# Placement in SBUF of the two split buffers `h_hi` and `h_lo` for the layer-0 expert activations

A Trainium2 kernel in raw Bass, reviewed for correctness before it was run.

## The reference

~~~python
import numpy as np
import jax
import jax.numpy as jnp
def _softmax(x, axis=-1):
    return jax.nn.softmax(x, axis=axis)
def _gelu(x):
    return jax.nn.gelu(x, approximate=True)
def _silu(x):
    return jax.nn.silu(x)
def _sigmoid(x):
    return jax.nn.sigmoid(x)
def _layernorm(x, axis=-1, eps=1e-05):
    m = jnp.mean(x, axis=axis, keepdims=True)
    v = jnp.var(x, axis=axis, keepdims=True)
    return (x - m) / jnp.sqrt(v + eps)
def _scatter_add(tgt, idx, src, axis=0):
    return tgt.at[idx].add(src)
def _segment_sum(src, seg, n):
    return jax.ops.segment_sum(src, seg, n)
kernel_name = 'mk_prb_d2_jaxref_r8_1374e3'
def setup_inputs(seed: int=0):
    np.random.seed(seed)
    _w = jnp.asarray
    def _L0_attn_setup():
        import jax, jax.numpy as jnp
        import numpy as np
        DIM = 128
        HEADS = 16
        HEAD_DIM = DIM // HEADS
        ROPE_BASE = 500000.0
        SCALE = HEAD_DIM ** (-0.5)
        def _rope_cos_sin(T, dtype=jnp.float32):
            inv_freq = 1.0 / ROPE_BASE ** (jnp.arange(0, HEAD_DIM, 2, dtype=jnp.float32) / HEAD_DIM)
            t = jnp.arange(T, dtype=jnp.float32)
            freqs = t[:, None] * inv_freq[None, :]
            emb = jnp.concatenate([freqs, freqs], axis=-1)
            return (jnp.cos(emb).astype(dtype), jnp.sin(emb).astype(dtype))
        def _rotate_half(x):
            x1, x2 = jnp.split(x, 2, axis=-1)
            return jnp.concatenate([-x2, x1], axis=-1)
        def _apply_rope(x, cos, sin):
            return x * cos + _rotate_half(x) * sin
        key = jax.random.key(seed)
        k1, k2, k3 = jax.random.split(key, 3)
        B, T = (4, 512)
        x = jax.random.normal(k1, (B, T, DIM), dtype=jnp.float32)
        W_qkv = jax.random.normal(k2, (DIM, 3 * DIM), dtype=jnp.float32) * DIM ** (-0.5)
        W_out = jax.random.normal(k3, (DIM, DIM), dtype=jnp.float32) * DIM ** (-0.5)
        return {'x': x, 'W_qkv': W_qkv, 'W_out': W_out}
    _L0_attn_in = _L0_attn_setup()
    def _L0_ffn_setup():
        import jax, jax.numpy as jnp
        import numpy as np
        H = 128
        I = 64
        E = 64
        G = 8
        TOPK_GROUP = 4
        K = 8
        I_SH = 128
        SCALE = 2.5
        def _route(x, router_w, e_bias):
            T = x.shape[0]
            scores = jax.nn.sigmoid(x.astype(jnp.float32) @ router_w.T.astype(jnp.float32))
            sfc = jax.lax.stop_gradient(scores) + e_bias[None, :]
            group_scores = jax.lax.top_k(sfc.reshape(T, G, E // G), 2)[0].sum(-1)
            _, gidx = jax.lax.top_k(group_scores, TOPK_GROUP)
            gmask = jax.nn.one_hot(gidx, G, dtype=sfc.dtype).sum(1)
            smask = jnp.repeat(gmask, E // G, axis=1)
            masked = jnp.where(smask > 0, sfc, 0.0)
            _, topk_idx = jax.lax.top_k(masked, K)
            w = jnp.take_along_axis(scores, topk_idx, axis=1)
            w = w / (w.sum(-1, keepdims=True) + 1e-20)
            return (topk_idx, w * SCALE)
        key = jax.random.key(seed)
        ks = jax.random.split(key, 9)
        s = 0.02
        return {'hidden_states': jax.random.normal(ks[0], (2, 128, H), jnp.float32), 'router_w': jax.random.normal(ks[1], (E, H), jnp.float32) * s, 'e_bias': jnp.zeros((E,), jnp.float32), 'Wg': jax.random.normal(ks[2], (E, H, I), jnp.float32) * s, 'Wu': jax.random.normal(ks[3], (E, H, I), jnp.float32) * s, 'Wd': jax.random.normal(ks[4], (E, I, H), jnp.float32) * s, 'SWg': jax.random.normal(ks[5], (H, I_SH), jnp.float32) * s, 'SWu': jax.random.normal(ks[6], (H, I_SH), jnp.float32) * s, 'SWd': jax.random.normal(ks[7], (I_SH, H), jnp.float32) * s}
    _L0_ffn_in = _L0_ffn_setup()
    def _L1_attn_setup():
        import jax, jax.numpy as jnp
        import numpy as np
        WINDOW = 4
        TOPK = 8
        key = jax.random.key(seed)
        ks = jax.random.split(key, 14)
        B, N, D = (4, 256, 128)
        s = 0.02
        w = lambda k_, shp: jax.random.normal(k_, shp, jnp.float32) * s
        return {'mu': jax.random.normal(ks[0], (B, N, D), jnp.float32), 'Wq': w(ks[1], (D, D)), 'bq': jnp.zeros((D,), jnp.float32), 'Wk': w(ks[2], (D, D)), 'bk': jnp.zeros((D,), jnp.float32), 'Wv': w(ks[3], (D, D)), 'bv': jnp.zeros((D,), jnp.float32), 'Wm1': w(ks[4], (2 * D, D)), 'bm1': jnp.zeros((D,), jnp.float32), 'Wm2': w(ks[5], (D, D)), 'bm2': jnp.zeros((D,), jnp.float32), 'Wo': w(ks[6], (2 * D, D)), 'bo': jnp.zeros((D,), jnp.float32)}
    _L1_attn_in = _L1_attn_setup()
    def _L1_ffn_setup():
        import jax, jax.numpy as jnp
        import numpy as np
        DIM = 128
        N_EXPERTS = 8
        D_FF = 256
        TOP_K = 2
        key = jax.random.key(seed)
        ks = jax.random.split(key, 5)
        s = 0.02
        return {'x': jax.random.normal(ks[0], (2, 256, DIM), dtype=jnp.float32), 'gate_w': jax.random.normal(ks[1], (N_EXPERTS, DIM), dtype=jnp.float32) * s, 'w1': jax.random.normal(ks[2], (N_EXPERTS, D_FF, DIM), dtype=jnp.float32) * s, 'w2': jax.random.normal(ks[3], (N_EXPERTS, DIM, D_FF), dtype=jnp.float32) * s, 'w3': jax.random.normal(ks[4], (N_EXPERTS, D_FF, DIM), dtype=jnp.float32) * s}
    _L1_ffn_in = _L1_ffn_setup()
    _d = {'L0_attn_x': _L0_attn_in['x'], 'L0_attn_W_qkv': _L0_attn_in['W_qkv'], 'L0_attn_W_out': _L0_attn_in['W_out'], 'L0_ffn_router_w': _L0_ffn_in['router_w'], 'L0_ffn_e_bias': _L0_ffn_in['e_bias'], 'L0_ffn_Wg': _L0_ffn_in['Wg'], 'L0_ffn_Wu': _L0_ffn_in['Wu'], 'L0_ffn_Wd': _L0_ffn_in['Wd'], 'L0_ffn_SWg': _L0_ffn_in['SWg'], 'L0_ffn_SWu': _L0_ffn_in['SWu'], 'L0_ffn_SWd': _L0_ffn_in['SWd'], 'L1_attn_Wq': _L1_attn_in['Wq'], 'L1_attn_bq': _L1_attn_in['bq'], 'L1_attn_Wk': _L1_attn_in['Wk'], 'L1_attn_bk': _L1_attn_in['bk'], 'L1_attn_Wv': _L1_attn_in['Wv'], 'L1_attn_bv': _L1_attn_in['bv'], 'L1_attn_Wm1': _L1_attn_in['Wm1'], 'L1_attn_bm1': _L1_attn_in['bm1'], 'L1_attn_Wm2': _L1_attn_in['Wm2'], 'L1_attn_bm2': _L1_attn_in['bm2'], 'L1_attn_Wo': _L1_attn_in['Wo'], 'L1_attn_bo': _L1_attn_in['bo'], 'L1_ffn_gate_w': _L1_ffn_in['gate_w'], 'L1_ffn_w1': _L1_ffn_in['w1'], 'L1_ffn_w2': _L1_ffn_in['w2'], 'L1_ffn_w3': _L1_ffn_in['w3']}
    _x0 = _d['L0_attn_x']
    _d['L0_attn_x'] = jax.random.normal(jax.random.fold_in(jax.random.key(seed), 1), (32, 256, 128), dtype=_x0.dtype)
    del _x0
    return _d
def reference(L0_attn_x, L0_attn_W_qkv, L0_attn_W_out, L0_ffn_router_w, L0_ffn_e_bias, L0_ffn_Wg, L0_ffn_Wu, L0_ffn_Wd, L0_ffn_SWg, L0_ffn_SWu, L0_ffn_SWd, L1_attn_Wq, L1_attn_bq, L1_attn_Wk, L1_attn_bk, L1_attn_Wv, L1_attn_bv, L1_attn_Wm1, L1_attn_bm1, L1_attn_Wm2, L1_attn_bm2, L1_attn_Wo, L1_attn_bo, L1_ffn_gate_w, L1_ffn_w1, L1_ffn_w2, L1_ffn_w3):
    def _L0_attn_ref(x, W_qkv, W_out):
        import jax, jax.numpy as jnp
        import numpy as np
        DIM = 128
        HEADS = 16
        HEAD_DIM = DIM // HEADS
        ROPE_BASE = 500000.0
        SCALE = HEAD_DIM ** (-0.5)
        def _rope_cos_sin(T, dtype=jnp.float32):
            inv_freq = 1.0 / ROPE_BASE ** (jnp.arange(0, HEAD_DIM, 2, dtype=jnp.float32) / HEAD_DIM)
            t = jnp.arange(T, dtype=jnp.float32)
            freqs = t[:, None] * inv_freq[None, :]
            emb = jnp.concatenate([freqs, freqs], axis=-1)
            return (jnp.cos(emb).astype(dtype), jnp.sin(emb).astype(dtype))
        def _rotate_half(x):
            x1, x2 = jnp.split(x, 2, axis=-1)
            return jnp.concatenate([-x2, x1], axis=-1)
        def _apply_rope(x, cos, sin):
            return x * cos + _rotate_half(x) * sin
        B, T, D = x.shape
        H, hd = (HEADS, HEAD_DIM)
        qkv = (x @ W_qkv).reshape(B, T, 3, H, hd).transpose(2, 0, 3, 1, 4)
        q, k, v = (qkv[0], qkv[1], qkv[2])
        cos, sin = _rope_cos_sin(T, q.dtype)
        q = _apply_rope(q, cos, sin)
        k = _apply_rope(k, cos, sin)
        q_feat = jax.nn.elu(q * SCALE) + 1.0
        k_feat = jax.nn.elu(k) + 1.0
        kv = jnp.einsum('bhtd,bhtv->bhdv', k_feat, v)
        k_sum = k_feat.sum(axis=2)
        denom = jnp.maximum(jnp.einsum('bhtd,bhd->bht', q_feat, k_sum), 1e-06)
        out = jnp.einsum('bhtd,bhdv->bhtv', q_feat, kv) / denom[..., None]
        out = out.transpose(0, 2, 1, 3).reshape(B, T, D)
        return out @ W_out
    def _L0_ffn_ref(hidden_states, router_w, e_bias, Wg, Wu, Wd, SWg, SWu, SWd):
        import jax, jax.numpy as jnp
        import numpy as np
        H = 128
        I = 64
        E = 64
        G = 8
        TOPK_GROUP = 4
        K = 8
        I_SH = 128
        SCALE = 2.5
        def _route(x, router_w, e_bias):
            T = x.shape[0]
            scores = jax.nn.sigmoid(x.astype(jnp.float32) @ router_w.T.astype(jnp.float32))
            sfc = jax.lax.stop_gradient(scores) + e_bias[None, :]
            group_scores = jax.lax.top_k(sfc.reshape(T, G, E // G), 2)[0].sum(-1)
            _, gidx = jax.lax.top_k(group_scores, TOPK_GROUP)
            gmask = jax.nn.one_hot(gidx, G, dtype=sfc.dtype).sum(1)
            smask = jnp.repeat(gmask, E // G, axis=1)
            masked = jnp.where(smask > 0, sfc, 0.0)
            _, topk_idx = jax.lax.top_k(masked, K)
            w = jnp.take_along_axis(scores, topk_idx, axis=1)
            w = w / (w.sum(-1, keepdims=True) + 1e-20)
            return (topk_idx, w * SCALE)
        orig_shape = hidden_states.shape
        x = hidden_states.reshape(-1, orig_shape[-1])
        T = x.shape[0]
        topk_idx, topk_w = _route(x, router_w, e_bias)
        coef = jnp.zeros((T, E), topk_w.dtype).at[jnp.arange(T)[:, None], topk_idx].add(topk_w)
        g = jnp.einsum('th,ehi->tei', x, Wg)
        u = jnp.einsum('th,ehi->tei', x, Wu)
        h = jax.nn.silu(g) * u * coef[:, :, None]
        moe_out = jnp.einsum('tei,eih->th', h, Wd)
        shared = jax.nn.silu(x @ SWg) * (x @ SWu) @ SWd
        return (moe_out + shared).reshape(orig_shape)
    def _L1_attn_ref(mu, Wq, bq, Wk, bk, Wv, bv, Wm1, bm1, Wm2, bm2, Wo, bo):
        import jax, jax.numpy as jnp
        import numpy as np
        WINDOW = 4
        TOPK = 8
        B, N, D = mu.shape
        padded = jnp.pad(mu, ((0, 0), (WINDOW, 0), (0, 0)))
        neighbors = jnp.stack([padded[:, WINDOW - w:WINDOW - w + N, :] for w in range(1, WINDOW + 1)], axis=2)
        self_exp = jnp.broadcast_to(mu[:, :, None, :], neighbors.shape)
        h = jnp.concatenate([self_exp, neighbors], axis=-1)
        h = jax.nn.silu(h @ Wm1 + bm1) @ Wm2 + bm2
        local_msgs = h.mean(axis=2)
        q = mu @ Wq + bq
        k = mu @ Wk + bk
        v = mu @ Wv + bv
        scores = jnp.einsum('bnd,bmd->bnm', q, k) / np.sqrt(D).astype(np.float32)
        causal_mask = jnp.triu(jnp.ones((N, N), dtype=bool), k=1)
        scores = jnp.where(causal_mask[None], -jnp.inf, scores)
        if N > TOPK:
            topk_v, topk_i = jax.lax.top_k(scores, TOPK)
            bi = jnp.arange(B)[:, None, None]
            ni = jnp.arange(N)[None, :, None]
            sparse = jnp.full_like(scores, -jnp.inf).at[bi, ni, topk_i].set(topk_v)
            attn = jax.nn.softmax(sparse, axis=-1)
        else:
            attn = jax.nn.softmax(scores, axis=-1)
        glob = jnp.einsum('bnm,bmd->bnd', attn, v)
        return jnp.concatenate([local_msgs, glob], axis=-1) @ Wo + bo
    def _L1_ffn_ref(x, gate_w, w1, w2, w3):
        import jax, jax.numpy as jnp
        import numpy as np
        DIM = 128
        N_EXPERTS = 8
        D_FF = 256
        TOP_K = 2
        orig_shape = x.shape
        xf = x.reshape(-1, orig_shape[-1])
        scores = jnp.einsum('td,ed->te', xf, gate_w)
        probs = jax.nn.softmax(scores.astype(jnp.float32), axis=-1)
        weights, idx = jax.lax.top_k(probs, TOP_K)
        weights = weights / jnp.sum(weights, axis=-1, keepdims=True)
        weights = weights.astype(x.dtype)
        x1 = jax.nn.silu(jnp.einsum('td,efd->tef', xf, w1))
        x3 = jnp.einsum('td,efd->tef', xf, w3)
        out_all = jnp.einsum('tef,edf->ted', x1 * x3, w2)
        expert_outs = jnp.take_along_axis(out_all, idx[:, :, None], axis=1)
        result = jnp.einsum('tkd,tk->td', expert_outs, weights)
        return result.reshape(orig_shape)
    x = L0_attn_x
    xn = _layernorm(x, axis=-1)
    x = x + _L0_attn_ref(xn, L0_attn_W_qkv, L0_attn_W_out) + _L0_ffn_ref(xn, L0_ffn_router_w, L0_ffn_e_bias, L0_ffn_Wg, L0_ffn_Wu, L0_ffn_Wd, L0_ffn_SWg, L0_ffn_SWu, L0_ffn_SWd)
    xn = _layernorm(x, axis=-1)
    x = x + _L1_attn_ref(xn, L1_attn_Wq, L1_attn_bq, L1_attn_Wk, L1_attn_bk, L1_attn_Wv, L1_attn_bv, L1_attn_Wm1, L1_attn_bm1, L1_attn_Wm2, L1_attn_bm2, L1_attn_Wo, L1_attn_bo) + _L1_ffn_ref(xn, L1_ffn_gate_w, L1_ffn_w1, L1_ffn_w2, L1_ffn_w3)
    return x
_drawn_inputs = setup_inputs
def setup_inputs(seed=0):
    import zlib
    import numpy as np
    out = dict(_drawn_inputs(seed))
    spreads = {'L0_ffn_e_bias': (0.0, 0.8),
     'L1_attn_bq': (0.0, 2.0),
     'L1_attn_bk': (0.0, 2.0),
     'L1_attn_bv': (0.0, 2.0),
     'L1_attn_bm1': (0.0, 2.0),
     'L1_attn_bm2': (0.0, 1.984),
     'L1_attn_bo': (0.0, 0.55)}
    factors = {'L0_ffn_router_w': 8.0,
     'L0_ffn_Wg': 8.0,
     'L0_ffn_Wu': 8.0,
     'L0_ffn_Wd': 8.0,
     'L0_ffn_SWg': 8.0,
     'L0_ffn_SWu': 8.0,
     'L0_ffn_SWd': 8.0,
     'L1_attn_Wq': 23.64,
     'L1_attn_Wk': 19.575,
     'L1_attn_Wv': 16.81,
     'L1_attn_Wm1': 8.0,
     'L1_attn_Wm2': 7.825,
     'L1_ffn_gate_w': 8.0,
     'L1_ffn_w1': 8.0,
     'L1_ffn_w2': 8.0,
     'L1_ffn_w3': 8.0}
    for name, (base, spread) in spreads.items():
        noise = np.random.default_rng([zlib.crc32(name.encode()), seed]).standard_normal(out[name].shape)
        drawn = base * np.exp(spread * noise) if base else spread * noise
        out[name] = jnp.asarray(drawn.astype(out[name].dtype))
    for name, factor in factors.items():
        out[name] = (out[name] * factor).astype(out[name].dtype)
    return out
~~~

## The kernel before

This version passed the check below.

Parts that the change does not touch are left out, as marked.

~~~python
from contextlib import ExitStack
import concourse.bass as bass
import numpy as np
from concourse import mybir
FP32 = mybir.dt.float32
FP32R = mybir.dt.float32r
INT32 = mybir.dt.int32
ALU = mybir.AluOpType
ACT = mybir.ActivationFunctionType
AX = mybir.AxisListType.X
P = 128
SEQ = 256
TOKENS = 32 * SEQ
CHUNK = 512
ROWS = CHUNK // P
SEQS = CHUNK // SEQ
CHUNKS = TOKENS // CHUNK
HEADS, HEAD = 16, 8
ROPE_BASE = 500000.0
EXPERTS0, FF0, GROUPS0, TOP_GROUPS0, TOP0, SCALE0 = 64, 64, 8, 4, 8, 2.5
EXPERTS1, FF1, TOP1 = 8, 256, 2
WINDOW, TOP_KEYS = 4, 8
PAIRS0 = EXPERTS0 * FF0 // P
TILES0 = PAIRS0 + 1
HALVES1 = FF1 // P
PARTS1 = EXPERTS1 * HALVES1
FAR = -1.0e30
CHOSEN = -5.0e29
EPS_LN, EPS_DEN, EPS_W = 1e-5, 1e-6, 1e-20
KEYS = [(0, P), (P, SEQ)]
KEYCOLS = P + SEQ
STAGES_W = 10
DOWN_PART = 8
RING = 4
LAG0, LAG1 = 4, 3
TILES_UNDER_XS, TILES_UNDER_XST, TILES_UNDER_WEIGHTS = 8, 12, 22
HBUFS = 5
HI_BUFS, LO_BUFS, SPLIT_LATE = 1, 1, 3
COEF_TILES = 4
COEF_RING = 3
COEF_LOADS = PAIRS0 // COEF_TILES
TILES = CHUNKS * TILES0
SPARSE = CHUNKS - 1
SPARE1 = EXPERTS1 - 1
BLOCKS1 = TOP1 * SPARSE + SPARE1
REGION = SPARSE * CHUNK
SLOTS = EXPERTS1 * REGION + SPARE1 * CHUNK
SPARSE_UNITS = BLOCKS1 * HALVES1
UNITS1 = SPARSE_UNITS + PARTS1
STEPS = TILES + UNITS1 + 8
ROW1 = P + 2
COMBINE = UNITS1 - 3
COMBINED = STEPS - TILES - COMBINE
KEY0 = 1 << 17
BUFS1 = 5
XPLACES = 8
XBUFS = 3
YRING = 7
ATTENTION0 = [(1, "keys0"), (2, "k_rope"), (4, "q"), (5, "q_copy"), (6, "k_min"), (8, "q_cos"), (9, "q_sin"), (10, "q_min"),
              (12, "feat_exp"), (13, "q_feat"), (14, "k_feat"), (16, "kvsum"), (17, "kvmask"), (19, "num0"), (20, "num1"), (20, "mix0"),
              (24, "mix1"), (26, "mixT")]
FINISH0 = [(4, "yT"), (5, "y_add")]
ROUTE0 = [(0, "stats0"), (2, "norm0"), (4, "xT0"), (5, "x_lo0"), (8, "vr0"), (8, "vr1"), (9, "score"),
          (18, "choice"), (18, "pair4"), (19, "pair2"), (20, "pair1"), (21, "gtop"), (22, "gstrike"), (23, "groups"), (24, "top8"),
          (25, "strike"), (26, "weigh"), (28, "coefT")]
ROUTE0_SECOND = [(at + 2 if at < 10 else at + 1 if at < 14 else at, what) for at, what in ROUTE0]
ROUTE1 = [(5, "stats1"), (7, "norm1"), (8, "xT1"), (9, "x_lo1"), (10, "vl0"), (10, "vl1"), (11, "top1"), (12, "gate_exp"), (23, "softmax"), (30, "select"),
          (31, "prefix"), (39, "rank"), (40, "key"), (41, "first2"), (42, "slot"), (43, "send0"), (45, "send1"), (47, "send2"), (48, "send3"),
          (49, "send4"), (51, "send5"), (53, "send6"), (54, "send7")]
ROUTE1_THEN = [(at, what) for at, what in ROUTE1 if not what.startswith("send")] + [(43 + n, f"send{n}") for n in range(TOP1 * ROWS)]
ROUTE1_LAST = [(5, "stats1"), (7, "norm1"), (8, "xT1"), (9, "x_lo1"), (10, "vl0"), (10, "vl1"), (11, "top1"), (12, "gate_exp"), (14, "softmax"), (15, "select"),
               (16, "prefix"), (17, "rank"), (18, "key"), (19, "first2"), (20, "slot"), (20, "table"), (21, "send0"), (21, "send1"), (22, "send2"), (22, "send3"),
               (23, "send4"), (23, "send5"), (24, "send6"), (24, "send7")]
ROUTE1_DENSE = [(5, "stats1"), (7, "norm1"), (8, "xT1"), (9, "x_lo1"), (10, "vl0"), (10, "vl1"), (11, "top1"), (12, "gate_exp"), (23, "softmax"), (28, "select"),
                (30, "gates"), (33, "gatesT")]
ATTENTION1 = [(10, "q1"), (11, "v1"), (12, "s0"), (13, "s0_mask"), (13, "s1"), (14, "s1_mask"), (15, "top"), (16, "strike0"), (17, "strike1"),
              (18, "attend_exp"), (21, "sum0"), (22, "sum1"), (23, "p0"), (23, "near"), (24, "p1"), (24, "self"), (25, "add1"), (26, "hear1"), (26, "mixa"),
              (26, "add2"), (27, "hear2"), (27, "mixa_add"), (27, "add3"), (28, "hear3"), (28, "add4"), (29, "hear4"), (32, "mixl"), (32, "mixl_add")]
LATE1 = [(3, "near"), (3, "self"), (4, "mixa"), (4, "add1"), (5, "hear1"), (5, "mixa_add"), (5, "add2"), (6, "hear2"), (6, "add3"), (7, "hear3"),
         (7, "add4"), (8, "hear4"), (10, "mixl"), (11, "mixl_add")]
ATTENTION1_UNITS = [(at if what == "v1" else at + 2, what) for at, what in ATTENTION1 if what not in [late for _, late in LATE1]]
ATTENTION1_UNITS += [(SPARSE_UNITS + at, what) for at, what in LATE1]
PREP1 = [(28, "w1"), (29, "fold"), (30, "fold_lo"), (31, "zero")]
FIRST_ROWS = [(-5, "xsT", 0), (-4, "xs_lo", 0), (-3, "xsT", 1), (-2, "xs_lo", 1)]
PROLOGUE = ["stats0", "norm0", "split", "split", "xT0", "split", "x_lo0", "split", "vr0", "vr1", "split", "score", "split", "gate0", "gate1", "q", "q_copy",
            "choice", "pair4", "pair2", "pair1", "gtop", "gstrike", "groups", "top8", "strike", "weigh", "keys0",
            "coefT", "up0", "up1", "split", "split", "k_rope", "split", "k_min", "split"]
TILES_FIRST = 2
SPLITS_BEFORE = PROLOGUE.count("split")
SPLITS_FROM = 4
SPLITS1_FIRST, SPLITS1_EACH = 2, 2
SPLITS1 = [(14, "part0"), (16, "part1")]
EARLY0 = [(1, "q_cos"), (1, "q_sin"), (2, "q_min"), (5, "feat_exp"), (7, "q_feat"), (8, "k_feat"), (10, "kvsum"), (11, "kvmask"), (12, "num0"), (13, "num1"), (13, "mix0"),
          (14, "mix1"), (16, "mixT")]
TAKES = {"xT0": "x_lo0", "vr0": "score", "vr1": "score", "coefT": "coefT", "keys0": "keys0",
         "q": "q_copy", "kvsum": "kvmask", "num0": "mix0", "num1": "mix1", "mixT": "mixT", "yT": "y_add", "fold": "fold_lo",
         "xT1": "x_lo1", "vl0": "v1", "vl1": "v1", "rank": "key", "q1": "q1", "s0": "s0_mask", "s1": "s1_mask", "p0": "p0",
         "p1": "p1", "near": "near", "self": "add4", "mixa": "mixa_add", "mixl": "mixl_add", "xsT": "xs_lo", "ysT": "ys",
         "gatesT": "gatesT"}
def splits1(c):
    return SPLITS1_FIRST <= c < SPLITS1_FIRST + PARTS1 // SPLITS1_EACH
def make_plan():
    plan = [[] for _ in range(STEPS)]
    prologue = []
    n = 0
    for what in PROLOGUE:
        if what == "split":
            prologue.append((what, n))
            n += 1
        else:
            prologue.append((what, 0))
    for g in range(TILES):
        c, j = divmod(g, TILES0)
        steps = [(FINISH0, c - 1)] if c > 0 else []
        steps += [(ATTENTION0 if c > 0 else EARLY0, c)]
        steps += [(ROUTE0 if c > 0 else ROUTE0_SECOND, c + 1)] if c + 1 < CHUNKS else []
        steps += [(ROUTE1 if c < SPARSE else ROUTE1_LAST, c - 1), (ATTENTION1, c - 1)] if c > 0 else [(PREP1, 0)]
        steps += [(SPLITS1, c)] if splits1(c) else []
        plan[g] += [(what, c - 2) for at, what in (ROUTE1 if c < SPARSE else ROUTE1_THEN) if at == j + TILES0 and c > 1]
        plan[g] += [(what, key) for table, key in steps for at, what in table if at == j]
        if c == 0 and SPLITS_FROM <= g < TILES0 + SPLITS_FROM - SPLITS_BEFORE:
            plan[g].append(("split", g - SPLITS_FROM + SPLITS_BEFORE))
    for at, what, key in FIRST_ROWS:
        plan[TILES + at].append((what, key))
    for u, steps in enumerate(plan[TILES:]):
        t, f = divmod(u, HALVES1)
        if f == 0 and 3 <= t < BLOCKS1 + 3:
            steps += [("ys", t - 3)] + [(f"put{r}", t - 3) for r in range(ROWS)]
        if t + 2 < BLOCKS1:
            steps.append(("xs_lo" if f else "xsT", t + 2))
        if f == 1 and 2 <= t < BLOCKS1 + 2:
            steps.append(("ysT", t - 2))
        steps += [(what, CHUNKS - 1) for table in (FINISH0, ROUTE1_DENSE, ATTENTION1_UNITS) for at, what in table if at == u]
        steps += [("combine", c) for c in range(COMBINED) if u == COMBINE + c]
        steps += [(what, BLOCKS1) for at, what in ((3, "ysT"), (4, "last")) if u == UNITS1 - 1 + at]
    used, count, held, free = {}, [0, 0, 0], {}, [0, 1, 2]
    for g, steps in enumerate([prologue] + plan):
        for what, key in steps:
            if what in TAKES:
                assert free, (g - 1 - TILES, what, key, held)
                b = free.pop(0)
                used[what, key] = (b, count[b])
                count[b] += 1
                held.setdefault((TAKES[what], key), []).append(b)
            free += held.pop((what, key), [])
    return prologue, plan, used
def build_program(nc, x, ffn_w, att0_w, att0_f, att0_c, e_bias, att1_w, att1_f, att1_b, att1_c, common_c, out):
    ctx = ExitStack()
    with ctx:
        def sb(name, shape, dtype=FP32, within=ctx):
            return within.enter_context(nc.sbuf_tensor(name, [P] + list(shape), dtype))
        def sem(name):
            return ctx.enter_context(nc.semaphore(name))
        def dram(name, shape, dtype=FP32):
            return nc.dram_tensor(name, tuple(shape), dtype, kind="Internal").ap()
        slots_x = dram("slots_x", [SLOTS, ROW1])
        y_kept = dram("y_kept", [TOP1 * TOKENS + BLOCKS1 * CHUNK, P])
        x1_kept = dram("x1_kept", [CHUNKS, CHUNK, P])
        coef_kept = dram("coef_kept", [CHUNKS, EXPERTS0, CHUNK])
        gates_kept = dram("gates_kept", [EXPERTS1, CHUNK])
        w_kept = dram("w_kept", [PARTS1, P, 2 * 2 * P])
        xres = sb("xres", [RING, ROWS, P])
        xnT = sb("xnT", [2, 2, CHUNK], FP32R)
        xnT1 = sb("xnT1", [2, CHUNK], FP32R)
        coef = sb("coef", [ROWS, EXPERTS0])
        coefT = sb("coefT", [CHUNK // 2])
        coef_b = sb("coef_b", [COEF_RING, COEF_TILES, CHUNK])
        silu_h = sb("silu_h", [HBUFS, CHUNK])
        h_hi = sb("h_hi", [HI_BUFS, CHUNK], FP32R)
        h_lo = sb("h_lo", [LO_BUFS, CHUNK], FP32R)
        yT = sb("yT", [CHUNK])
        rows0 = sb("rows0", [CHUNK])
        rows1 = sb("rows1", [2, ROWS, ROW1])
        empty = sb("empty", [ROWS, ROW1])
        mix_a = sb("mix_a", [CHUNK])
        k_low = mix_a
        common = sb("common", [3 * P + 8 + 16 + 64 + BLOCKS1 + ROWS])
        ident, neg_before, neg_ones = common[:, 0:P], common[:, P:2 * P], common[:, 2 * P:3 * P]
        region0, steps16, upto8, numbers, row_of = (common[:, 3 * P + a:3 * P + b] for a, b in (
            (0, 8), (8, 24), (24, 88), (88, 88 + BLOCKS1), (88 + BLOCKS1, 88 + BLOCKS1 + ROWS)))
        w_out = sb("w_out", [P])
        stats = sb("stats", [2, ROWS, 6])
        mean_var = sb("mean_var", [2, ROWS, 2])
        rstd = sb("rstd", [2, ROWS])
        shift = sb("shift", [2, ROWS])
        minus_half = sb("minus_half", [ROWS])
        c0 = sb("att0_const", [P + 4 * SEQ + HEADS])
        same_head = c0[:, 0:P]
        cosq, sinq, cosk, sink = (c0[:, P + n * SEQ:P + (n + 1) * SEQ] for n in range(4))
        head_of = c0[:, P + 4 * SEQ:]
        w0 = sb("w0", [2, P], FP32R)
        w_kvr = sb("w_kvr", [2 * P + EXPERTS0])
        x_plain = sb("x_plain", [CHUNK])
        bias0 = sb("bias0", [EXPERTS0])
        kf = sb("kf", [CHUNK])
        qf = sb("qf", [CHUNK])
        q_turned = sb("q_turned", [CHUNK])
        tmp0 = sb("tmp0", [CHUNK])
        mix_rows = tmp0
        v0 = sb("v0", [2, ROWS, P + 1])
        kv = sb("kv", [SEQS, P + HEADS])
        den_inv = sb("den_inv", [ROWS * HEADS])
        score0 = sb("score0", [ROWS * EXPERTS0])
        sfc = sb("sfc", [ROWS * EXPERTS0])
        struck = sb("struck", [ROWS * EXPERTS0])
        hi4, lo4 = (struck[:, n * P:(n + 1) * P].rearrange("p (g e) -> p g e", e=4) for n in range(2))
        hi2, mi2, lo2 = (coef[:, n].rearrange("p (g e) -> p g e", e=2) for n in range(3))
        g_a = sb("g_a", [ROWS, GROUPS0])
        g_top = sb("g_top", [ROWS, 8])
        g_four = sb("g_four", [ROWS, 8])
        g_m = sb("g_m", [ROWS, GROUPS0])
        best0 = sb("best0", [ROWS, 8])
        wsum0 = sb("wsum0", [ROWS])
        causal = sb("causal", [KEYCOLS])
        w1 = sb("w1", [2, 3 * P], FP32R)
        w_vl = sb("w_vl", [P + EXPERTS1 + 2])
        w_local = sb("w_local", [P])
        b1 = sb("b1", [6])
        b_q, b_k, b_v, b_m1, b_m2, b_o = (b1[:, n:n + 1] for n in range(6))
        b_qk, b_qb = b_q, b_k
        q_key_bias = sb("q_key_bias", [ROWS])
        best1 = sb("best1", [ROWS, 8])
        top_neg = sb("top_neg", [ROWS])
        psum1 = sb("psum1", [ROWS])
        gate = sb("gate", [ROWS, EXPERTS1])
        gtop = sb("gtop", [ROWS, 8])
        gtwo = sb("gtwo", [ROWS, 8])
        gleft = sb("gleft", [ROWS, EXPERTS1])
        gsel = sb("gsel", [ROWS + 1, EXPERTS1])
        gsum = sb("gsum", [ROWS])
        gbefore = sb("gbefore", [ROWS + 1, EXPERTS1])
        left = sb("left", [EXPERTS1])
        gkey = sb("gkey", [ROWS, EXPERTS1])
        gkeys = sb("gkeys", [ROWS, 8])
        gmatch = sb("gmatch", [ROWS, TOP1, EXPERTS1])
        gw = sb("gw", [ROWS, TOP1])
        slot_of = sb("slot_of", [ROWS, TOP1], INT32)
        counted = sb("counted", [EXPERTS1, 16])
        tiles_e = sb("tiles_e", [EXPERTS1])
        upto = sb("upto", [EXPERTS1, EXPERTS1])
        ends = sb("ends", [EXPERTS1])
        past = sb("past", [BLOCKS1, EXPERTS1])
        expert_of = sb("expert_of", [BLOCKS1])
        begins = sb("begins", [BLOCKS1])
        y_to = sb("y_to", [XPLACES, ROWS], INT32)
        y_past = sb("y_past", [ROWS])
        y_row = sb("y_row", [XPLACES, ROWS])
        block_row = sb("block_row", [BLOCKS1], INT32)
        block_w = sb("block_w", [BLOCKS1], INT32)
        early = ExitStack()
        w_raw = sb("w_raw", [STAGES_W, 3, P], within=early)
        raw1 = sb("raw1", [4 * P + EXPERTS1], within=early)
        f1 = sb("f1", [4 * P], within=early)
        w_m2T, w_ol, w_og, w_kT = (f1[:, n * P:(n + 1) * P] for n in range(4))
        early.close()
        qT = sb("qT", [CHUNK])
        kT = sb("kT", [CHUNK])
        v1 = sb("v1", [CHUNK])
        scores = sb("scores", [SEQS, KEYCOLS])
        rest = sb("rest", [SEQS, KEYCOLS])
        near = sb("near", [SEQS, WINDOW + SEQ])
        at_msg = ExitStack()
        part_raw = sb("part_raw", [SPLITS1_EACH, 2, P], within=at_msg)
        part_split = sb("part_split", [SPLITS1_EACH, 2, 2, P], FP32R, within=at_msg)
        at_msg.close()
        msg = sb("msg", [3, CHUNK])
        ffn0 = ExitStack()
        w_two = sb("w_two", [PAIRS0 // 2, 5 * 2, P], FP32R, within=ffn0)
        w_last = sb("w_last", [2 * 2, P], FP32R, within=ffn0)
        w_dn = sb("w_dn", [PAIRS0 // 2 + 1, P], within=ffn0)
        ffn0.close()
        at_rows = ExitStack()
        xs = sb("xs", [XPLACES, ROWS, ROW1], within=at_rows)
        xsT = sb("xsT", [XBUFS, 2, CHUNK], FP32R, within=at_rows)
        at_rows.close()
        y_back = sb("y_back", [XPLACES * ROWS * ROW1 + XBUFS * 2 * CHUNK])[:, 0:YRING * TOP1 * CHUNK].rearrange("p (b k n) -> p b k n", b=YRING, k=TOP1)
        w_block = sb("w_block", [BUFS1, HALVES1, 2, 2, P], FP32R)
        w_down = sb("w_down", [BUFS1, HALVES1, P])
        ys = sb("ys", [BUFS1, ROWS, P])
        x1_back = sb("x1_back", [SPARSE - 6, CHUNK])
        raw0 = silu_h[:, :, :].rearrange("p a b -> p (a b)")[:, 0:P]
        def bank(name):
            return ctx.enter_context(nc.psum_tensor(name, [P, CHUNK], FP32))
        ps_gate = [bank("ps_gate0"), bank("ps_gate1")]
        ps_up = [bank("ps_up0"), bank("ps_up1")]
        ps_y = bank("ps_y")
        ps_side = [bank("ps_side0"), bank("ps_side1"), bank("ps_side2")]
        x_in = [sem(f"x_in{n}") for n in range(RING)]
        w_in = [sem(f"w_in{n}") for n in range(STAGES_W)]
        common_in, raw0_in, kvr_in, c0_in, w_out_in, bias0_in = (sem(n) for n in ("common_in", "raw0_in", "kvr_in", "c0_in", "w_out_in", "bias0_in"))
        w_dn_in = [sem(f"w_dn_in{n}") for n in range(PAIRS0 // 2 // DOWN_PART + 1)]
        raw1_in, causal_in, f1_in, b1_in = (sem(n) for n in ("raw1_in", "causal_in", "f1_in", "b1_in"))
        part_in, w_kept_out = sem("part_in"), sem("w_kept_out")
        zero_out, x1_out, gates_out, gates_in, x1_in, stored = (sem(n) for n in ("zero_out", "x1_out", "gates_out", "gates_in", "x1_in", "stored"))
        sent = [sem("sent0"), sem("sent1")]
        wb_in, wd_in = ([sem(f"{n}{b}") for b in range(BUFS1)] for n in ("wb_in", "wd_in"))
        xs_in, landed = ([sem(f"{n}{b}") for b in range(XPLACES)] for n in ("xs_in", "landed"))
        y_in = [sem(f"y_in{n}") for n in range(YRING)]
        pe_gate, pe_up, pe_down, pe_mix = (sem(n) for n in ("pe_gate", "pe_up", "pe_down", "pe_mix"))
        act_silu, act_y = (sem(n) for n in ("act_silu", "act_y"))
        dve_h1, dve_h = (sem(n) for n in ("dve_h1", "dve_h"))
        coef_out, coef_in = sem("coef_out"), [sem(f"coef_in{n}") for n in range(COEF_RING)]
        coef_first = [sem(f"coef_first{n}") for n in range(COEF_TILES)]
        act_whi, pool_wlo, act_part, pool_part = sem("act_whi"), sem("pool_wlo"), sem("act_part"), sem("pool_part")
        act_hhi, pool_hlo, pool_h = sem("act_hhi"), sem("pool_hlo"), sem("pool_h")
        side_done = [sem(f"side_done{n}") for n in range(3)]
        side_read = [sem(f"side_read{n}") for n in range(3)]
        dve_const, act_w0, dve_w0, pool_clear, pool_zero, act_w1, dve_w1, act_fold, dve_table = (
            sem(n) for n in ("dve_const", "act_w0", "dve_w0", "pool_clear", "pool_zero", "act_w1", "dve_w1", "act_fold", "dve_table"))
        act_plain, act_xhi0, act_xhi1 = (sem(n) for n in ("act_plain", "act_xhi0", "act_xhi1"))
        dve_var, pool_rstd, act_norm = ([sem(f"{n}{layer}") for layer in range(2)] for n in ("dve_var", "pool_rstd", "act_norm"))
        coef_rows = sem("coef_rows")
        pool_krope, pool_kmin, pool_qrope, pool_qmin = (
            sem(n) for n in ("pool_krope", "pool_kmin", "pool_qrope", "pool_qmin"))
        q_in, dve_qhalves = sem("q_in"), sem("dve_qhalves")
        act_kexp, act_qexp, act_qrelu, dve_kfeat, pool_qfeat = (
            sem(n) for n in ("act_kexp", "act_qexp", "act_qrelu", "dve_kfeat", "pool_qfeat"))
        dve_gate, act_gate, dve_sel, dve_slot, dve_gw, dve_gates, pool_mark, pool_before, dve_logit1, dve_strike1, act_attend, dve_sum, act_keys = (
            sem(n) for n in ("dve_gate", "act_gate", "dve_sel", "dve_slot", "dve_gw", "dve_gates", "pool_mark", "pool_before", "dve_logit1",
                                 "dve_strike1", "act_attend", "dve_sum", "act_keys"))
        dve_add, act_msg, pool_heard = (sem(n) for n in ("dve_add", "act_msg", "pool_heard"))
        act_xshi, dve_y_row, pool_y_to, dve_out, dve_last = (sem(n) for n in ("act_xshi", "dve_y_row", "pool_y_to", "dve_out", "dve_last"))
        dve_own = sem("dve_own")
        prologue, plan, used = make_plan()
        def done(what, key):
            b, n = used[what, key]
            return side_done[b], n + 1
        def read(what, key):
            b, n = used[what, key]
            return side_read[b], n + 1
        def wait_bank(eng, what, key):
            b, n = used[what, key]
            if n > 0:
                eng.wait_ge(side_read[b], n)
            return ps_side[b]
        def side_bank(what, key):
            return ps_side[used[what, key][0]]
        def f32(ap):
            return ap.bitcast(FP32)
        def seqs(ap):
            return ap.rearrange("p (s t) -> p s t", s=SEQS)
        def sent_all(eng, c):
            eng.wait_ge(sent[c % 2], 16 * TOP1 * ROWS * (c // 2 + 1))
        def x1_at(c):
            if c < SPARSE - 6:
                return x1_back[:, c]
            if c < SPARSE - 2:
                return coef_b[:, 2, c - SPARSE + 6]
            return (kf, qf)[c - SPARSE + 2][:, :]
        def pair(s):
            return range(2 * s, 2 * s + 2)
        def by_row(ap):
            return ap.rearrange("p (r e) -> p r e", r=ROWS)
        def flat(ap):
            return ap.rearrange("p r d -> p (r d)")
        def tile_of(g):
            return divmod(g, TILES0)
        def scaled_before(g):
            if g >= TILES:
                return CHUNKS * PAIRS0 + max(g - TILES - SPARSE_UNITS, 0)
            c, j = tile_of(g)
            return c * PAIRS0 + j
        def odd(g):
            return 0 <= g < TILES and g % TILES0 % 2 == 1
        def odd_before(g):
            c, j = tile_of(g)
            return c * (PAIRS0 // 2) + j // 2
        def odd_at(n):
            c, k = divmod(n, PAIRS0 // 2)
            return c * TILES0 + 2 * k + 1
        def by_pool(g):
            return TILES0 <= g < TILES and scaled(g) and not odd(g)
        def pool_coefs_before(g):
            c, j = tile_of(g)
            return max(c - 1, 0) * (PAIRS0 // 2) + (j + 1) // 2 if c > 0 else 0
        def dve_before(g):
            return scaled_before(g) - pool_coefs_before(g) if g < TILES else scaled_before(g) - (CHUNKS - 1) * (PAIRS0 // 2)
        def wait_coef(eng, g, wait):
            q, k = divmod(scaled_before(g), COEF_TILES)
            if q == 0:
                eng.wait_ge(coef_first[k], 2 * 16)
            elif wait:
                eng.wait_ge(coef_in[q % COEF_RING], 2 * 16 * (q // COEF_RING + (q % COEF_RING > 0)))
            return q, k
        def weights0(j):
            if j == TILES0 - 1:
                parts = w_last[:, :, :]
            else:
                parts = w_two[:, j // 2, 4:10] if j % 2 else w_two[:, j // 2, 0:4]
            return parts.rearrange("p (a b) d -> p a b d", b=2)
        def raw_of(n):
            return w_raw[:, n % STAGES_W, 0:2 + n % 2]
        def dense(g):
            return TILES + SPARSE_UNITS <= g < TILES + UNITS1
        def scaled(g):
            return dense(g) or g < TILES and g % TILES0 < PAIRS0
        ffn1_w = ffn_w[TILES0:]
        x_rows = x.rearrange("(c r p) d -> c p r d", r=ROWS, p=P)
        last_rows = out.rearrange("(c r p) d -> c p r d", r=ROWS, p=P)[CHUNKS - 1]
        out_rows = out.rearrange("(c p r) d -> c p (r d)", r=ROWS, p=P)
        y_rows = y_kept[0:TOP1 * TOKENS].rearrange("(k c p r) d -> c p k (r d)", k=TOP1, c=CHUNKS, p=P)
        place = [(s, at, width) for s in range(SEQS) for at, width in KEYS]
        MIX1 = [(2 * s + n, 2 * s + v, (s, k)) for s in range(SEQS) for n, v, k in ((0, 0, 0), (1, 0, 1), (1, 1, 2))]
        def sync(eng):
            def load_weights(n):
                eng.dma_start(raw_of(n), ffn_w[n, :, 0:(2 + n % 2) * P].rearrange("p (k d) -> p k d", k=2 + n % 2)).then_inc(w_in[n % STAGES_W], 16)
            def load_x(c):
                eng.dma_start(xres[:, c % RING], x_rows[c]).then_inc(x_in[c % RING], 16)
            def clear(c):
                if c == 0:
                    eng.wait_ge(pool_clear, 2)
                    eng.dma_start(slots_x[EXPERTS1 * REGION:].rearrange("(p m r) d -> p m (r d)", p=P, m=SPARE1),
                                  flat(empty).unsqueeze(1).to_broadcast([P, SPARE1, ROWS * ROW1])).then_inc(zero_out, 16)
                rows = slots_x[0:EXPERTS1 * REGION].rearrange("(e c p r) d -> c p e (r d)", e=EXPERTS1, c=SPARSE, p=P)[c]
                eng.wait_ge(zero_out, 16 * (c + 1))
                eng.dma_start(rows, flat(empty).unsqueeze(1).to_broadcast([P, EXPERTS1, ROWS * ROW1])).then_inc(zero_out, 16)
            load_x(0)
            eng.dma_start(raw0, att0_w[:, 0:P]).then_inc(raw0_in, 16)
            eng.dma_start(w_kvr[:, :], att0_w[:, P:]).then_inc(kvr_in, 16)
            eng.dma_start(common[:, :], common_c).then_inc(common_in, 16)
            for n in range(STAGES_W // 2):
                load_weights(n)
            eng.dma_start(bias0[:, :], e_bias.partition_broadcast(P)).then_inc(bias0_in, 16)
            for n in range(STAGES_W // 2, STAGES_W):
                load_weights(n)
            eng.dma_start(c0[:, :], att0_c).then_inc(c0_in, 16)
            load_x(1)
            even = ffn_w[0:PAIRS0, :, 2 * P:].rearrange("(n t) p d -> t p n d", t=2)[0]
            for n in range(PAIRS0 // 2 // DOWN_PART):
                these = slice(n * DOWN_PART, (n + 1) * DOWN_PART)
                eng.dma_start(w_dn[:, these], even[:, these]).then_inc(w_dn_in[n], 16)
            eng.dma_start(w_dn[:, PAIRS0 // 2], ffn_w[PAIRS0, :, 2 * P:]).then_inc(w_dn_in[-1], 16)
            def load_rest(n):
                if n == 15:
                    eng.dma_start(w_out[:, :], att0_f).then_inc(w_out_in, 16)
                elif n == TILES0 - 9:
                    eng.dma_start(raw1[:, :], att1_w).then_inc(raw1_in, 16)
                    eng.dma_start(f1[:, :], att1_f).then_inc(f1_in, 16)
                    eng.dma_start(b1[:, :], att1_b).then_inc(b1_in, 16)
                elif n == TILES0 - 6:
                    load_x(2)
                elif n == TILES0 - 3:
                    eng.dma_start(causal[:, :], att1_c).then_inc(causal_in, 16)
                    load_x(3)
            def keep_coef(c):
                eng.wait_ge(*read("coefT", c))
                blocks = coef_kept[c].rearrange("e (i h t) -> h e i t", h=2, t=P)
                for h in range(2):
                    eng.dma_start(blocks[h], coefT[h * EXPERTS0:(h + 1) * EXPERTS0, :].rearrange("p (i t) -> p i t", t=P)).then_inc(coef_out, 16)
                eng.wait_ge(coef_out, 2 * 16 * (c + 1))
            def load_coef_tile(k):
                rows = coef_kept[0].rearrange("(t h) n -> h t n", h=2)
                for h in range(2):
                    eng.dma_start(coef_b[h * FF0:(h + 1) * FF0, 0, k], rows[h, k].partition_broadcast(FF0)).then_inc(coef_first[k], 16)
            def turn_q(c):
                eng.wait_ge(*read("q", c))
                if c > 0:
                    eng.wait_ge(pool_qrope, c)
                for t in range(2):
                    eng.dma_start(q_turned[t * P // 2:(t + 1) * P // 2], qf[(1 - t) * P // 2:(2 - t) * P // 2]).then_inc(q_in, 16)
            split_first = [what for what, _ in prologue if what in ("split", "coefT")].index("coefT")
            loaded = 2
            for n in range(TILES0):
                if n == split_first:
                    turn_q(0)
                    keep_coef(0)
                    for k in range(COEF_TILES):
                        load_coef_tile(k)
                    load_coef(eng, 0, 1)
                tile = max(g for g, steps in enumerate([prologue] + plan) if ("split", n) in steps) - 1
                while loaded < COEF_LOADS and tile >= max(COEF_TILES * (loaded - COEF_RING + 1), 2):
# ... lines 472 to 593 left out
        def tensor(eng):
# ... lines 595 to 627 left out
            def last_products(g):
# ... lines 629 to 634 left out
                if odd(g):
                    n, w = odd_before(g), weights0(j)[:, 2]
                    hi, lo = h_hi[:, n % HI_BUFS], h_lo[:, n % LO_BUFS]
                    eng.wait_ge(act_hhi, n + 1)
                    eng.matmul(ps_y[:, :], w[:, 0], hi, start=False, stop=False)
# ... lines 640 to 1218 left out
        def scalar(eng):
# ... lines 1220 to 1227 left out
            def h_round(g):
                n = odd_before(g)
                eng.wait_ge(dve_h, dve_before(g) + 1)
                if n >= HI_BUFS:
                    eng.wait_ge(pe_down, odd_at(n - HI_BUFS) + 1)
                eng.copy(h_hi[:, n % HI_BUFS], silu_h[:, g % HBUFS]).then_inc(act_hhi)
            def y_out(c):
                if c > 0:
# ... lines 1236 to 1401 left out
        def gpsimd(eng):
# ... lines 1403 to 1492 left out
            def h_rest(g):
                n = odd_before(g)
                eng.wait_ge(act_hhi, n + 1)
                if n >= LO_BUFS:
                    eng.wait_ge(pe_down, odd_at(n - LO_BUFS) + 1)
                eng.tensor_tensor(h_lo[:, n % LO_BUFS], silu_h[:, g % HBUFS], f32(h_hi[:, n % HI_BUFS]), ALU.subtract).then_inc(pool_hlo)
            eng.memset(empty[:, :, :], 0.0).then_inc(pool_clear)
            for n, (what, key) in enumerate(prologue):
# ... lines 1501 to 1530 left out
def shape_constants():
# ... lines 1532 to 1543 left out
    angle = np.tile(np.concatenate([freqs, freqs], 1), (1, HEADS))
# ... lines 1545 to 1556 left out
def kernel(**inputs):
# ... lines 1558 to 1586 left out
    args = [nc.dram_tensor(f"in_{k}", v.shape, mybir.dt.from_np(v.dtype), kind="ExternalInput").ap() for k, v in arrays.items()]
    out = nc.dram_tensor("out", (TOKENS, P), FP32, kind="ExternalOutput").ap()
# ... lines 1589 to 1592 left out
~~~

## The change

`h_hi` and `h_lo` hold the rounded part and the remainder of the hidden activations of the odd layer-0 tiles, and nothing in layer 1 uses them. The change moves their allocation from the permanent part of SBUF into the `ffn0` group, after the layer-0 weights. That group's space is released at `ffn0.close()` and given again to the buffers of the sparse layer-1 phase. The permanent area shrinks by 4 KiB per partition, and no instruction or semaphore changes.

~~~diff
--- before.py
+++ after.py
@@ -165,10 +165,8 @@
         coef = sb("coef", [ROWS, EXPERTS0])
         coefT = sb("coefT", [CHUNK // 2])
         coef_b = sb("coef_b", [COEF_RING, COEF_TILES, CHUNK])
         silu_h = sb("silu_h", [HBUFS, CHUNK])
-        h_hi = sb("h_hi", [HI_BUFS, CHUNK], FP32R)
-        h_lo = sb("h_lo", [LO_BUFS, CHUNK], FP32R)
         yT = sb("yT", [CHUNK])
         rows0 = sb("rows0", [CHUNK])
         rows1 = sb("rows1", [2, ROWS, ROW1])
         empty = sb("empty", [ROWS, ROW1])
@@ -267,8 +265,10 @@
         ffn0 = ExitStack()
         w_two = sb("w_two", [PAIRS0 // 2, 5 * 2, P], FP32R, within=ffn0)
         w_last = sb("w_last", [2 * 2, P], FP32R, within=ffn0)
         w_dn = sb("w_dn", [PAIRS0 // 2 + 1, P], within=ffn0)
+        h_hi = sb("h_hi", [HI_BUFS, CHUNK], FP32R, within=ffn0)
+        h_lo = sb("h_lo", [LO_BUFS, CHUNK], FP32R, within=ffn0)
         ffn0.close()
         at_rows = ExitStack()
         xs = sb("xs", [XPLACES, ROWS, ROW1], within=at_rows)
         xsT = sb("xsT", [XBUFS, 2, CHUNK], FP32R, within=at_rows)
~~~

## The check

The check is the build for the chip, then a run in the instruction-level simulator with its race detector on. The run must end, and the outputs must be finite and agree with the reference within bounds. The ways it can end:

A. it passes
B. a data race: two accesses to the same memory (SBUF, PSUM or DRAM) that nothing orders, a PSUM bank conflict among them
C. a semaphore race: a wait that different increments can meet, or an increment or clear that is not ordered with a wait and can change what the wait sees
D. deadlock or hang: instructions wait on each other for ever, whether the build finds the cycle, the simulator stops, or the run times out
E. NaN or inf turns up in an output or on the way
F. wrong values: finite, but they differ from the reference by more than the check allows
G. a read of memory that was never written or still holds another tile's data, or an access out of bounds
H. the build refuses the kernel: no space, an operand or instruction that the hardware rules do not allow, or a check of the builder such as low-precision accumulation
I. the chip stops the program with an error

## The review, before the run

The edit changes addresses only, so the main question is which bytes `h_hi` and `h_lo` now share, and with whom.

**Overlay arithmetic (fp32 elements per partition, from the start of `w_two`)**
- Layer-0 side:
  - `w_two` is 16·10·128 = 20480, so 0..20480.
  - `w_last` is 20480..20992.
  - `w_dn` is 17·128 = 2176, so 20992..23168.
  - `h_hi` is 23168..23680 and `h_lo` is 23680..24192.
- Layer-1 side, after `ffn0.close()`:
  - `xs` is 8·4·130 = 4160, so 0..4160.
  - `xsT` is 3·2·512 = 3072, so 4160..7232.
  - `y_back` covers the same 0..7232.
  - `w_block` is 5120, so 7232..12352.
  - `w_down` is 1280, so 12352..13632.
  - `ys` is 2560, so 13632..16192.
  - `x1_back` is (15−6)·512 = 4608, so 16192..20800.

No tensor is allocated after `x1_back` in the visible code; `raw0` is a view of `silu_h`. The highest byte of the second overlay is at 20800, and the moved buffers start at 23168. They share bytes with nothing, although their group is formally closed.

**Lifetime, supposing an overlap existed.** This is the place that deserves the least trust. Odd tiles run to `odd_at(255)` = 15·33+31 = 526, with TILES = 528. Loads into `xs` and `w_block` begin during the last chunk, gated by `TILES_UNDER_XS` and `TILES_UNDER_WEIGHTS`. Those gates protect weight tiles, not `h_hi`. Had the pair been put first in the group, `xs` would land on it while later odd tiles still use it. Placed last, it is out of reach.

**The gates still hold.** The offset of each layer-1 buffer from `w_two` is unchanged. Two tiles take 1280 elements. `xs` ends at 4160, under 4 pairs or 8 tiles; `xsT` ends at 7232, under 6 pairs or 12 tiles; `w_down` ends at 13632, under 11 pairs or 22 tiles. These are the constants 8, 12 and 22. Putting the pair before `w_two` inside the group would have broken this.

**Other overlay.** `early` (3840+520+512 = 4872) lies under `qT` through `msg`, which end at 5128, so it does not reach `ffn0`. These tensors all move down together by 1024 elements, so their mutual overlaps are as before.

**Space.** The permanent area loses 1024 elements and the group gains 1024. The layer-0 side (23168 before) was already the taller one, so the peak is exactly as before. A kernel that fitted still fits.

**Alignment.** The shift is 4096 bytes, so every tensor except `h_hi` and `h_lo` keeps its alignment modulo any smaller power of two. The Trainium skill's SBUF page asks only for element-size starts.

**Use after close.** `w_two`, `w_last` and `w_dn` are already used after `ffn0.close()`, and that version passed. `h_hi` and `h_lo` follow the same pattern.

**Ordering on the pair itself.**
- `h_round` waits `dve_h`, and `pe_down` at `odd_at(n - HI_BUFS) + 1`, before it rewrites `h_hi`.
- `h_rest` waits `act_hhi` at n+1, and `pe_down` for `h_lo`.
- PE waits `act_hhi` at n+1 before the visible product. With one buffer each, `pe_down` of the previous odd tile frees both.
- The pool's read of `h_hi` precedes PE's use of `h_lo`, so it should be covered by the same `pe_down`. The wait on `pool_hlo` is in an omitted part that did not change.

**Uses elsewhere.** `odd(g)` requires `g < TILES`, so dense layer-1 tiles never touch the pair. The visible references are the PE products, `h_round` and `h_rest`.

**Shapes, dtype, numerics.** Shapes stay `[1, CHUNK]` in FP32R and every value is computed as before. Both buffers are written before they are read. No count or wait changes, so deadlock and semaphore races are as in the earlier version.

The remaining risk is an SBUF allocation in the omitted lines, or an allocator that does not reuse space as a stack.

Chances: A 94%, B 2.5%, C 0.3%, D 0.4%, E 0.3%, F 0.8%, G 0.7%, H 0.9%, I 0.1%.
Forecast: A.

## The result

The version passed the check. It also gave the right result on a Trainium2 chip.

## An earlier try

An earlier version of this change read memory that it had not written, or went out of bounds:

~~~text
RuntimeError: Attempt to read data for sbuf tensor h_hi (id: 101) accessed memory that's potentially conflicting with
  - w_two (line 151, 
~~~

From that version to this one:

~~~diff
--- before.py
+++ after.py
@@ -260,31 +260,29 @@
         at_msg = ExitStack()
         part_raw = sb("part_raw", [SPLITS1_EACH, 2, P], within=at_msg)
         part_split = sb("part_split", [SPLITS1_EACH, 2, 2, P], FP32R, within=at_msg)
         at_msg.close()
         msg = sb("msg", [3, CHUNK])
         ffn0 = ExitStack()
         w_two = sb("w_two", [PAIRS0 // 2, 5 * 2, P], FP32R, within=ffn0)
         w_last = sb("w_last", [2 * 2, P], FP32R, within=ffn0)
         w_dn = sb("w_dn", [PAIRS0 // 2 + 1, P], within=ffn0)
+        h_hi = sb("h_hi", [HI_BUFS, CHUNK], FP32R, within=ffn0)
+        h_lo = sb("h_lo", [LO_BUFS, CHUNK], FP32R, within=ffn0)
         ffn0.close()
         at_rows = ExitStack()
         xs = sb("xs", [XPLACES, ROWS, ROW1], within=at_rows)
         xsT = sb("xsT", [XBUFS, 2, CHUNK], FP32R, within=at_rows)
         at_rows.close()
         y_back = sb("y_back", [XPLACES * ROWS * ROW1 + XBUFS * 2 * CHUNK])[:, 0:YRING * TOP1 * CHUNK].rearrange("p (b k n) -> p b k n", b=YRING, k=TOP1)
         w_block = sb("w_block", [BUFS1, HALVES1, 2, 2, P], FP32R)
         w_down = sb("w_down", [BUFS1, HALVES1, P])
         ys = sb("ys", [BUFS1, ROWS, P])
-        at_back = ExitStack()
-        h_hi = sb("h_hi", [HI_BUFS, CHUNK], FP32R, )
-        h_lo = sb("h_lo", [LO_BUFS, CHUNK], FP32R, )
-        at_back.close()
         x1_back = sb("x1_back", [SPARSE - 6, CHUNK])
         raw0 = silu_h[:, :, :].rearrange("p a b -> p (a b)")[:, 0:P]
         def bank(name):
             return ctx.enter_context(nc.psum_tensor(name, [P, CHUNK], FP32))
         ps_gate = [bank("ps_gate0"), bank("ps_gate1")]
         ps_up = [bank("ps_up0"), bank("ps_up1")]
         ps_y = bank("ps_y")
         ps_side = [bank("ps_side0"), bank("ps_side1"), bank("ps_side2")]
         x_in = [sem(f"x_in{n}") for n in range(RING)]
~~~

## Which parts matter

Each of these was run through the same check:

- the change without its part at lines 169 to 170 (from `h_hi = sb("h_hi", [HI_BUFS, CHUNK], FP32R)`) of the kernel before: was refused by the build ("ValueError: Tensor name 'h_hi' already used (TensorDebugInfo(tensor_name='h_hi', format='NHC', shape=VecI64([128, 1, 512]))) /   line 1591, in kernel: build_program(nc, *args, out) /   line 271, in build_program: h_hi = sb("h_hi", [HI_BUFS, CHUNK], FP32R, within=ffn0)")

## Why

The change moves bytes and alters no instruction or wait, so it holds if the new place is free whenever `h_hi` and `h_lo` are live. The visible allocations settle that by counting fp32 elements per partition from the start of `w_two`.

**The new place.** `w_two` takes 0..20480, `w_last` ends at 20992 and `w_dn` at 23168. `h_hi` then takes 23168..23680 and `h_lo` 23680..24192. After `ffn0.close()` allocation starts again at 0 and climbs through `xs`/`xsT` (the same bytes as `y_back`), `w_block`, `w_down` and `ys`, and ends with `x1_back` at 20800. The pair lies above all of it. It shares bytes with nothing, although its group is closed, so no ordering against another tensor's use of those bytes is needed.

**The earlier try decides the point.** There the pair stood after `ys`, with the default `within=ctx`. The layer-1 side had reached 16192, so `h_hi` was at 16192..16704 and `h_lo` at 16704..17216. Both lie inside `w_two`.

One entry of `w_two` is 1280 elements: 512 for the even tile and 768 for the odd one. Entry 12 is 15360..16640 and entry 13 is 16640..17920. By that count `h_hi` covered the end of the weights of j = 25 and the first 64 elements of j = 26. `h_lo` covered the rest of j = 26 and the first 64 elements of j = 27.

`make_plan` places the splits that fill `w_two` in the prologue and in the steps of `c == 0`, while odd tiles use the pair in every chunk. The two are live together and no wait could make that sharing right. The tool named this pair of tensors: a read of `h_hi` "potentially conflicting with" `w_two`.

The group `at_back` in that try was empty, because neither `sb` call passed `within=at_back`. Passing it would have left the addresses of `h_hi` and `h_lo` unchanged, still inside `w_two`, and would also have put `x1_back` on top of them (not run).

**Its position in the group.** If the pair stood first, `xs` at 0..4160 would cover it. `TILES_UNDER_XS` is 8, so by its name `xs` may be filled while later odd tiles still need the pair (not run; the wait itself is in omitted lines).

**Space and gates.** The permanent part loses 1024 elements and the group gains 1024, so the peak is unchanged. The offset of each layer-1 buffer from `w_two` is also unchanged. `xs` still ends within 8 tiles of weights, `xsT` within 12 and `w_down` within 22.

**Ordering on the pair itself.** `h_round` waits on `pe_down` at `odd_at(n - HI_BUFS) + 1` before it rewrites `h_hi`. `h_rest` waits on `act_hhi` and on `pe_down`. These lines are untouched.

**The run with a part left out.** Keeping the old declarations is refused because the name `h_hi` is already used. That shows the two halves of the edit belong together; it says nothing about sharing.

**Not settled.** The tool text is cut off, so it does not show which instruction made the refused read or whether other tensors were listed.

## On a chip

The Trainium skill's overview calls the engines independent, and unsynchronised access to shared memory a real hazard. Here the recorded chip run also gave the right result, and by the allocation arithmetic the pair shares no bytes, so the move adds no shared bytes for timing between it and other tensors to upset.

## The review in hindsight

The forecast was right, and the overlay arithmetic decided it: the layer-1 side ends at 20800 and the pair starts at 23168. The same list of intervals explains the earlier try, since the end of `ys` at 16192 lies inside `w_two`.

One step is wrong. Under the gates the review says that "Putting the pair before `w_two` inside the group would have broken this". The offsets would have changed, but the gates would have held. `w_two` would start 1024 elements later, so each layer-1 buffer would end 1024 elements earlier in the weights: `w_down` would end at 12608 of `w_two`, under 10 pairs, and the constants 8, 12 and 22 would still cover it. What that order would expose is the pair itself, as the review had already said under lifetimes.

The review also weighed first and last place inside the group but not a place after `ffn0.close()`, which is the slip that really occurred.

## What to carry to other kernels

When a buffer moves into or near a region that is released and given out again, write the start and end of every tensor on both sides and compare them with lifetimes. A buffer declared after the release can land on the released tensors even if it is meant to be permanent, as the earlier try showed. Check also that each allocation names its group: a group that is opened and closed with nothing entered in it releases nothing.
